# A change to a kernel

A Trainium2 kernel in raw Bass. Each change is traced through the code before it is run; then its result is given, and at the end why.

## The reference

~~~python
import numpy as np
import jax
import jax.numpy as jnp
def _softmax(x, axis=-1):
    return jax.nn.softmax(x, axis=axis)
def _gelu(x):
    return jax.nn.gelu(x, approximate=True)
def _silu(x):
    return jax.nn.silu(x)
def _sigmoid(x):
    return jax.nn.sigmoid(x)
def _layernorm(x, axis=-1, eps=1e-05):
    m = jnp.mean(x, axis=axis, keepdims=True)
    v = jnp.var(x, axis=axis, keepdims=True)
    return (x - m) / jnp.sqrt(v + eps)
def _scatter_add(tgt, idx, src, axis=0):
    return tgt.at[idx].add(src)
def _segment_sum(src, seg, n):
    return jax.ops.segment_sum(src, seg, n)
kernel_name = 'mk_adaln_ffn_d1_seqx_r4_d3d012'
def setup_inputs(seed: int=0):
    np.random.seed(seed)
    _w = jnp.asarray
    def _rec_inputs():
        import jax
        import jax.numpy as jnp
        _rk = jax.random.key(seed)
        x = -1.394e-06 + 0.9999 * jax.random.normal(jax.random.fold_in(_rk, 1), (4, 512, 512), jnp.float32)
        _lenS = 512 - jax.random.randint(jax.random.fold_in(_rk, 7), (4,), 0, max(1, 512 // 4) + 1, jnp.int32)
        _lenS2 = 512 - jax.random.randint(jax.random.fold_in(_rk, 8), (4,), 0, max(1, 512 // 4) + 1, jnp.int32)
        cond_2048 = -0.00499425 + 1.0058 * jax.random.normal(jax.random.fold_in(_rk, 11), (4, 512), jnp.float32)
        return (x, cond_2048)
    x, cond_2048 = _rec_inputs()
    def _L0_cond_setup():
        import jax, jax.numpy as jnp
        import numpy as np
        B, T, D = (16, 128, 512)
        key = jax.random.key(seed)
        k0, k1, k2, k3 = jax.random.split(key, 4)
        scale = 1.0 / np.sqrt(D)
        return {'initial_state': jax.random.normal(k0, (B, D), jnp.float32), 'inputs': jax.random.normal(k1, (B, T, D), jnp.float32), 'W_ih': jax.random.normal(k2, (D, 3 * D), jnp.float32) * scale, 'W_hh': jax.random.normal(k3, (D, 3 * D), jnp.float32) * scale, 'b_ih': jnp.zeros((3 * D,), jnp.float32), 'b_hh': jnp.zeros((3 * D,), jnp.float32)}
    _L0_cond_all = _L0_cond_setup()
    _L0_cond_in = {k: v for k, v in _L0_cond_all.items() if k in ('W_ih', 'W_hh', 'b_ih', 'b_hh')}
    del _L0_cond_all
    def _L0_ffn_setup():
        import jax, jax.numpy as jnp
        import numpy as np
        B, T, D, E, H = (4, 512, 512, 4, 2048)
        TOPK = 2
        CAPACITY_FACTOR = 1
        key = jax.random.key(seed)
        k0, k1, k2, k3 = jax.random.split(key, 4)
        x = jax.random.normal(k0, (B, T, D), dtype=jnp.float32)
        Wg = jax.random.normal(k1, (D, E), dtype=jnp.float32) * 0.02
        bg = jnp.zeros((E,), dtype=jnp.float32)
        W1 = jax.random.normal(k2, (E, D, H), dtype=jnp.float32) * (1.0 / np.sqrt(D))
        W2 = jax.random.normal(k3, (E, H, D), dtype=jnp.float32) * (1.0 / np.sqrt(H))
        return {'x': x, 'Wg': Wg, 'bg': bg, 'W1': W1, 'W2': W2}
    _L0_ffn_all = _L0_ffn_setup()
    _L0_ffn_in = {k: v for k, v in _L0_ffn_all.items() if k in ('Wg', 'bg', 'W1', 'W2')}
    del _L0_ffn_all
    return {'x': x, 'cond_2048': cond_2048, 'L0_cond_W_ih': _L0_cond_in['W_ih'], 'L0_cond_W_hh': _L0_cond_in['W_hh'], 'L0_cond_b_ih': _L0_cond_in['b_ih'], 'L0_cond_b_hh': _L0_cond_in['b_hh'], 'L0_ffn_Wg': _L0_ffn_in['Wg'], 'L0_ffn_bg': _L0_ffn_in['bg'], 'L0_ffn_W1': _L0_ffn_in['W1'], 'L0_ffn_W2': _L0_ffn_in['W2']}
def reference(x, cond_2048, L0_cond_W_ih, L0_cond_W_hh, L0_cond_b_ih, L0_cond_b_hh, L0_ffn_Wg, L0_ffn_bg, L0_ffn_W1, L0_ffn_W2):
    import jax
    import jax.numpy as jnp
    def _L0_cond_ref(initial_state, inputs, W_ih, W_hh, b_ih, b_hh):
        import jax, jax.numpy as jnp
        import numpy as np
        B, T, D = (16, 128, 512)
        def cell(h, x):
            gi = x @ W_ih + b_ih
            gh = h @ W_hh + b_hh
            i_r, i_z, i_n = jnp.split(gi, 3, axis=-1)
            h_r, h_z, h_n = jnp.split(gh, 3, axis=-1)
            r = jax.nn.sigmoid(i_r + h_r)
            z = jax.nn.sigmoid(i_z + h_z)
            n = jnp.tanh(i_n + r * h_n)
            h_new = (1.0 - z) * n + z * h
            return (h_new, h_new)
        xs = jnp.swapaxes(inputs, 0, 1)
        _, hs = jax.lax.scan(cell, initial_state, xs)
        return jnp.swapaxes(hs, 0, 1)
    def _L0_ffn_ref(x, Wg, bg, W1, W2):
        import jax, jax.numpy as jnp
        import numpy as np
        B, T, D, E, H = (4, 512, 512, 4, 2048)
        TOPK = 2
        CAPACITY_FACTOR = 1
        Bq, Tq, Dq = x.shape
        N = Bq * Tq
        capacity = int(N * CAPACITY_FACTOR / E)
        flat_x = x.reshape(N, Dq)
        logits = flat_x @ Wg + bg
        top_vals, top_idx = jax.lax.top_k(logits, TOPK)
        sparse = jnp.full_like(logits, -jnp.inf)
        sparse = sparse.at[jnp.arange(N)[:, None], top_idx].set(top_vals)
        probs = jax.nn.softmax(sparse, axis=-1)
        out = jnp.zeros_like(flat_x)
        for i in range(E):
            assigned = (top_idx == i).any(axis=-1)
            score = jnp.where(assigned, probs[:, i], -jnp.inf)
            sel_p, sel_idx = jax.lax.top_k(score, capacity)
            p = jnp.where(jnp.isfinite(sel_p), sel_p, 0.0)[:, None]
            tok = flat_x[sel_idx]
            h = jax.nn.gelu(tok @ W1[i], approximate=False)
            y = h @ W2[i] * p
            out = out.at[sel_idx].add(y)
        return out.reshape(Bq, Tq, Dq)
    x = x + _L0_ffn_ref(_L0_cond_ref(cond_2048, x, L0_cond_W_ih, L0_cond_W_hh, L0_cond_b_ih, L0_cond_b_hh), L0_ffn_Wg, L0_ffn_bg, L0_ffn_W1, L0_ffn_W2)
    return x
_drawn_inputs = setup_inputs
def setup_inputs(seed=0):
    import zlib
    import numpy as np
    out = dict(_drawn_inputs(seed))
    spreads = {'L0_cond_b_ih': (0.0, 0.1), 'L0_cond_b_hh': (0.0, 0.1), 'L0_ffn_bg': (0.0, 0.1)}
    factors = {'cond_2048': 3.948}
    for name, (base, spread) in spreads.items():
        noise = np.random.default_rng([zlib.crc32(name.encode()), seed]).standard_normal(out[name].shape)
        drawn = base * np.exp(spread * noise) if base else spread * noise
        out[name] = jnp.asarray(drawn.astype(out[name].dtype))
    for name, factor in factors.items():
        out[name] = (out[name] * factor).astype(out[name].dtype)
    return out
~~~

## The kernel

This version passes the check below. Parts that the changes do not touch are left out, as marked.

~~~python
from contextlib import ExitStack
import numpy as np
import concourse.bass as bass
from concourse import mybir
ALU = mybir.AluOpType
ACT = mybir.ActivationFunctionType
AX = mybir.AxisListType
RMAX = bass.bass_isa.ReduceOp.max
F32 = mybir.dt.float32
F16 = mybir.dt.float16
BF16 = mybir.dt.bfloat16
I32 = mybir.dt.int32
P = 128
SEG = 16
BURN = 8
ROUGH = 20
FILLED = 24
TOL = float(2.0 ** -30)
SCALE_TO = 10
HIDDEN_TO = float(2.0 ** -16)
# ... lines 21 to 27 stand in the diff
    CAP = N // E
    L = T // SEG
    COLS = NB * SEG
    KD = D // P
# ... lines 32 to 34 left out
    ROW = D + E
    GCOLS = 512
    NC_ = N // GCOLS
    STEPS_C = GCOLS // COLS
    NCAND = 2 ** SEARCH_BITS
    GI_RING = 3
    assert 2 * COLS == P and KD == 4 and NC_ == 4 and STEPS_C == BURN == 8 and NG == 4 and E == 4
    with ExitStack() as ctx:
        def sb(name, shape, dt=F32):
            return ctx.enter_context(nc.sbuf_tensor(name, shape, dt))
        def sem(name):
            return ctx.enter_context(nc.semaphore(name))
        ps = ctx.enter_context(nc.psum_tensor("ps", [P, 8, 512], F32))
        big = sb("big", [P, 3 * KD * N])
        wa = sb("wa", [P, KD * H])
        wb = sb("wb", [P, KD * 3 * D])
        hx = sb("hx", [P, (L + 1) * KD * COLS])
        gi = big[:, :].rearrange("p (n j g c) -> p n j g c", n=NC_, j=KD, g=3)
        CHUNK_GI = 3 * KD * GCOLS
        gi_rz = big[:, :].bitcast(F16).rearrange("p (n j q) -> p n j q", n=NC_, j=KD)[:, :, :, 0:4 * GCOLS].rearrange(
            "p n j (i g c) -> p n j i g c", i=2, g=2)
        WM = KD * H
        w_parts = {W1: big[:, 0:WM].bitcast(F16).rearrange("p (i m) -> p i m", i=2),
                   W2: big[:, WM:2 * WM].bitcast(F16).rearrange("p (i m) -> p i m", i=2)}
        w1p = w_parts[W1].rearrange("p i (k h) -> p i k h", k=KD)
        w2p = w_parts[W2].rearrange("p i (k d) -> p i k d", k=KH)
        hid = big[:, 2 * WM:3 * WM].bitcast(F16).rearrange("p (i k c) -> p i k c", i=2, k=KH)
# ... lines 62 to 70 left out
        whh_parts = wa[:, 0:KD * 3 * D].bitcast(F16).rearrange("p (k i m) -> p k i m", k=KD, i=2)
        wih_parts = wb[:, :].bitcast(F16).rearrange("p (i k m) -> p i k m", i=2, k=KD)
        x_first = wa[:, KD * 3 * D:KD * 4 * D].rearrange("p (k c) -> p k c", k=KD)
        xT = hx[:, 0:KD * N].rearrange("p (n k c) -> p n k c", n=NC_, k=KD)
        x_parts = hx[:, 0:KD * N].bitcast(F16).rearrange("p (n i k c) -> p n i k c", n=NC_, i=2, k=KD)
# ... lines 76 to 79 left out
        y = hx[:, NG * ROW:NG * (ROW + D)].rearrange("p (g d) -> p g d", g=NG)
        hid_full = hx[:, NG * (ROW + D):NG * (ROW + D) + HID_RING * CAP].rearrange("p (m c) -> p m c", m=HID_RING)
        tokT = hx[:, NG * (ROW + D) + HID_RING * CAP:NG * (ROW + D) + HID_RING * CAP + KD * CAP].bitcast(F16).rearrange(
            "p (i k c) -> p i k c", i=2, k=KD)
        rows_sb = big[:, WM:2 * WM].rearrange("p (n d) -> p n d", d=D)
        gone = [KD * 3 * D]
# ... lines 86 to 88 left out
        rz = gru_tmp(2 * KD * COLS).rearrange("p (j g c) -> p j g c", j=KD, g=2)
        rn = gru_tmp(KD * COLS).rearrange("p (j c) -> p j c", j=KD)
        cand_in = gru_tmp(KD * COLS).rearrange("p (j c) -> p j c", j=KD)
        cand = gru_tmp(KD * COLS).rearrange("p (j c) -> p j c", j=KD)
        zh = gru_tmp(KD * COLS).rearrange("p (j c) -> p j c", j=KD)
# ... lines 94 to 100 left out
        ocand = sb("ocand", [P, KD, COLS])
        ocand_s = ocand[:, :, :].rearrange("p j (b s) -> p j b s", s=SEG)
        halves = sb("halves", [P, 2, KD, 2, COLS], F16)
        halves_s = halves[:, :, :, :, :].rearrange("p d k i (b s) -> p d k i b s", s=SEG)
        diag = sb("diag", [P, P], BF16)
        carried = sb("carried", [P, 2, KD, COLS])
        assert later[0] <= 3 * KD * N
        ident = sb("ident", [P, P])
        ones = sb("ones", [P, P])
        onesb = sb("onesb", [P, P], BF16)
        before = sb("before", [P, P], BF16)
# ... lines 112 to 114 left out
        bhh = sb("bhh", [P, 12])
# ... lines 116 to 127 left out
        slots = gi_full[:, 0:2, :].rearrange("p r c -> p (r c)").bitcast(F16).rearrange("p (n c) -> p n c", n=NT)
        sq = sb("sq", [P, KD * H // GCOLS])
        first_w1 = ((3, 0, gi_full[:, :, :].rearrange("p r c -> p (r c)")),
                    (3, GI_RING * GCOLS, carried[:, :, :, :].rearrange("p i k c -> p (i k c)"))) + tuple(
# ... lines 132 to 136 left out
        chunk_peak = sb("chunk_peak", [P, 4])
        x_peak = sb("x_peak", [P, 6])
        hid_scale = sb("hid_scale", [P, 1])
        un_hid_in = sb("un_hid_in", [P, 1])
# ... lines 141 to 147 stand in the diff
        lg = sb("lg", [P, NT, E])
        earlier = sb("earlier", [P, E, E])
        rank = sb("rank", [P, NT, E])
        lmax = sb("lmax", [P, NT])
# ... lines 152 to 154 left out
        steps_i = sb("steps_i", [P, SEARCH_PASSES, NCAND], I32)
        trial = sb("trial", [P, E, NCAND], I32)
# ... lines 157 to 166 left out
        slot_no = sb("slot_no", [P, P], F16)
# ... lines 168 to 170 left out
        in_group = sb("in_group", [P, E, NT, NG], F16)
        tok_group = sb("tok_group", [P, E, NT, NG], F16)
        tok_id = sb("tok_id", [P, NT], F16)
        idx = sb("idx", [P, NG], I32)
        idx_out = sb("idx_out", [P, NG], I32)
        p_out = sb("p_out", [P, NG])
        wg_s = sb("wg_s", [P, KD, E])
        wg_parts = sb("wg_parts", [P, KD, 2 * E], F16)
        same32 = sb("same32", [P, P])
        un_lg = sb("un_lg", [P, 1])
        lg_ps = ps[:, 4, 0:L * 2 * E].rearrange("p (l e) -> p l e", l=L)
        lg_sum = ps[:, 4, L * 2 * E:2 * L * 2 * E].rearrange("p (l e) -> p l e", l=L)
        lg_again = ps[:, 5, 0:NT * E].rearrange("p (n e) -> p n e", n=NT)
        gate_ps = ps[:, 0:4, 0:3 * COLS].rearrange("p j (g c) -> p j g c", g=3)
# ... lines 185 to 191 stand in the diff
        S = {name: sem(name) for name in names}
        S["stage_loaded"] = [sem(f"stage_loaded_{c}") for c in range(4)]
        S["wih_loaded"] = [sem(f"wih_loaded_{g}") for g in range(3)]
        W1_PIECES = tuple((n, at) for n in FIRST_ORDER for at in range(0, first_w1[n][2].shape[1], GCOLS))
# ... lines 196 to 201 left out
        whh_src = w_hh.rearrange("(k p) m -> p k m", p=P)
        wih_src = w_ih.rearrange("(k p) m -> p k m", p=P)
        w_src = {W1: w1.rearrange("e (c p) h -> e p c h", p=P),
                 W2: w2.rearrange("e (c k p) d -> e p c k d", p=P, c=CHUNKS)}
        rows_dst = hs_rows.rearrange("(c n v) d -> v c n d", v=2, c=COLS)
# ... lines 207 to 231 left out
        GI_TO = float(2.0 ** -16)
        BIAS_TO = float(2.0 ** -8)
# ... lines 234 to 255 left out
        def _(sp):
            for k in range(2):
                sp.dma_start(x_first[:, 2 * k:2 * k + 2, :], x_t[:, CHUNK_ORDER[0], 2 * k:2 * k + 2, :]
# ... lines 259 to 262 left out
            for n in range(1, NC_ - 1):
                sp.dma_start(xT[:, n, :, :], x_t[:, CHUNK_ORDER[n], :, :]).then_inc(S["x_loaded"][n - 1], 16)
# ... lines 265 to 279 left out
            sp.wait_ge(S["gru_over"], 1)
# ... lines 281 to 293 left out
            for q in range(NT // ROW_GROUP):
                ns = slice(q * ROW_GROUP, (q + 1) * ROW_GROUP)
                sp.wait_ge(S["rows_copied"], (q + 1) * ROW_GROUP)
                for v in range(2):
                    sp.dma_start(rows_dst[v, :, ns, 0:D], rows_sb[v * COLS:(v + 1) * COLS, ns, :]).then_inc(S["rows_stored"], 16)
                if q == 0:
                    sp.wait_ge(S["probs_in"], 1)
                    for v in range(2):
                        sp.dma_start(rows_dst[v, :, :, D:ROW], prob[v * COLS:(v + 1) * COLS, :, :]
                                     ).then_inc(S["probs_stored"], 16)
# ... lines 304 to 308 left out
            sp.wait_ge(S["rows_stored"], 32 * (NT // ROW_GROUP))
            sp.wait_ge(S["probs_stored"], 32)
            sp.wait_ge(S["scattered"], 16 * NG * E)
        @block.tensor
        def _(pe):
# ... lines 314 to 348 left out
            def unit(h, j, k, src, products, stop):
                for w in products:
                    for g in range(3):
                        mm = pe.matmul(gate_ps[:, j, g, :], whh_parts[:, k, w, (4 * g + j) * P:(4 * g + j + 1) * P],
                                       halves[:, src, k, h, :], start=False,
                                       stop=(stop and w == products[-1]), skip_group_check=True)
                if stop:
                    mm.then_inc(S["gates_mm"], 1)
            def inject(j, c, cols, parts, steps):
                pe.wait_ge(S["rn_done"], steps + j + 1)
# ... lines 359 to 364 stand in the diff
                    mm = pe.matmul(lg_ps[:, l, :], halves[:, i % 2, k, :, :].rearrange("p i c -> p (i c)"), wg_parts[:, k, :],
                                   start=(k == 0), stop=(k == KD - 1), skip_group_check=True)
                return mm
            def place(i):
                return (i // STEPS_C + CHUNK_ORDER[0]) % NC_, slice(i % STEPS_C * COLS, (i % STEPS_C + 1) * COLS)
# ... lines 370 to 380 left out
            def gates(src, c, cols, base, low_base, steps):
                seen = set()
                done = dict.fromkeys(range(KD), 0)
                for h, j, k in ORDER:
# ... lines 385 to 387 left out
                    if (h, k) not in seen:
                        seen.add((h, k))
# ... lines 390 to 392 left out
                            by = LOW_BY[k]
                            pe.wait_ge(S["low_ready" if by == "P" else "last_low_ready"],
                                       low_base + LOW_BY[:k].count(by) + 1)
                    done[j] += 1
# ... lines 397 to 402 stand in the diff
                gates_rough(i % 2, i)
            pe.wait_ge(S["whh_ready"], WHH_PIECES)
            for i in range(ROUGH, FIRST + L):
                if i < FILLED:
# ... lines 407 to 413 left out
                if i > FIRST:
                    if i == FIRST + 1:
                        pe.wait_ge(S["wg_split"], 1)
# ... lines 417 to 420 left out
            logits(FIRST + L).then_inc(S["lg_mm"], 1)
            def run(base, low_base, steps):
                for c in range(NC_):
                    with pe.Fori(0, STEPS_C // 2) as i:
                        for u in range(2):
                            done = KD * STEPS_C * c + 4 * u
                            gates(u, c, bass.ds(2 * COLS * i + u * COLS, COLS), base + 8 * i + done,
                                  low_base + 8 * i + done, steps + 8 * i + done)
            def any_apart(count):
                pe.wait_ge(S["worst_ready"], count)
                pe.matmul(ps[0:1, 7, 511:512], worst[:, 2:3], ones[:, 0:1], start=True, stop=True).then_inc(S["worst_mm"], 1)
            def states_of(n, k):
                return hs[:, k, 2 * n + 1:2 * n + 3, :].rearrange("p l c -> p (l c)")
            def turn_rows(n):
                if n >= 4:
                    pe.wait_ge(S["rows_copied"], n - 3)
                for k in range(KD):
                    mm = pe.transpose(ps[:, n % 4, k * P:(k + 1) * P], states_of(n, k), ident[:, :])
                mm.then_inc(S["turned"], 1)
            pe.wait_ge(S["lg_kept"], 1)
            pe.matmul(lg_sum, same32[:, :], lg_halves, start=True, stop=True, skip_group_check=True).then_inc(S["lg_mm"], 1)
# ... lines 442 to 445 left out
            with pe.If(more > 0):
# ... lines 447 to 459 left out
                mm.then_inc(S["lg_mm"], 1)
# ... lines 461 to 469 left out
            pe.wait_ge(S["gru_over"], 1)
# ... lines 471 to 542 left out
            pe.wait_ge(S["group_made"], 1)
            token_list(0)
            pe.wait_ge(S["rows_copied"], NT)
# ... lines 546 to 552 left out
        def _(act):
            for k in range(2):
                act.dma_start(wih_sb[:, 2 * k:2 * k + 2, 0:D], wih_src[:, 2 * k:2 * k + 2, 0:D]
                              ).then_inc(S["first_loaded"][k], 16)
# ... lines 557 to 562 stand in the diff
            act.activation(worst[:, 3:4], ones[:, 0:1], ACT.Sigmoid).then_inc(S["tables"], 1)
            act.wait_ge(S["tables"], 1)
            act.wait_ge(S["bias_ready"], 1)
            def wih_high(k):
                act.activation(wih_parts[:, HIGH, k, :], wih_sb[:, k, :], ACT.Copy,
                               scale=scale[:, WIH:WIH + 1]).then_inc(S["wih_high"], 1)
            def whh_high(k):
# ... lines 570 to 589 left out
            def first_tile(m):
                keep_tile(m, gi_scale[:, 0:1], gates_scale[:, 0:1])
# ... lines 592 to 613 left out
            def step(base):
                def sig(j):
                    act.wait_ge(S["gates_mm"], base + j + 1)
                    act.activation(rz[:, j, :, :], gate_ps[:, j, 0:2, :], ACT.Sigmoid,
# ... lines 618 to 629 left out
            for i in range(FIRST + L):
                step(KD * i)
                if i in SQUARES_AT:
                    part, at = W1_PIECES[SQUARES_AT[i]]
                    act.wait_ge(S["first_w1_loaded"][SQUARES_AT[i]], 16)
                    act.activation(square, first_w1[part][2][:, at:at + GCOLS], ACT.Square,
                                   accum_out=sq[:, SQUARES_AT[i]:SQUARES_AT[i] + 1]).then_inc(S["sq_done"], 1)
# ... lines 637 to 646 left out
            def exponents(count):
                act.wait_ge(S["exp_in"], count)
                act.activation(prob[:, :, :], lg[:, :, :], ACT.Exp).then_inc(S["exp_done"], 1)
            act.activation(worst[:, 3:4], ones[:, 0:1], ACT.Exp).then_inc(S["tables"], 1)
            act.wait_ge(S["lg_mm"], 1)
            act.copy(lg_halves, lg_ps[:, :, :]).then_inc(S["lg_kept"], 1)
# ... lines 653 to 656 left out
            with act.If(more > 0):
# ... lines 658 to 663 left out
                act.activation(worst[:, 3:4], ones[:, 0:1], ACT.Exp).then_inc(S["tables"], 1)
                exponents(2)
            def copy_rows(n):
                act.wait_ge(S["turned"], n + 1)
                act.copy(rows_sb[:, n, :], ps[:, n % 4, :]).then_inc(S["rows_copied"], 1)
# ... lines 669 to 712 left out
        def _(pool):
# ... lines 714 to 720 left out
            pool.affine_select(out=columns, in_=columns, compare_op=ALU.is_ge, fill=1.0, base=-COLS,
                               pattern=[[0, 2], [-1, COLS]], channel_multiplier=1).then_inc(S["pool_consts"], 1)
            pool.wait_ge(S["pool_consts"], 3)
            pool.memset(before[0:COLS, :], 0.0).then_inc(S["pool_consts"], 1)
            pool.wait_ge(S["pool_consts"], 4)
            pool.affine_select(out=columns[0:COLS], in_=columns[0:COLS], compare_op=ALU.is_ge, fill=1.0, base=0,
                               pattern=[[0, 2], [-1, COLS]], channel_multiplier=1).then_inc(S["consts_pool"], 1)
# ... lines 728 to 747 left out
            for v in range(2):
                pool.affine_select(out=both, in_=both, compare_op=ALU.not_equal, fill=1.0, base=-v * COLS,
                                   pattern=[[0, 2], [-1, COLS]], channel_multiplier=1).then_inc(S["orders_made"], 1)
# ... lines 751 to 758 left out
            pool.tensor_tensor(warm[:, :], ones[:, 0:1], ones[:, 0:1], ALU.mult).then_inc(S["warmed"], 1)
            def step(before, after, dst, base, low):
                def carry(j):
# ... lines 762 to 764 left out
                    pool.tensor_tensor(zh[:, j, :], rz[:, j, 1, :], before(j), ALU.mult).then_inc(S["zh_done"], 1)
# ... lines 766 to 776 left out
            def held(i):
                if i < ROUGH:
                    return lambda j: halves[:, i % 2, j, HIGH, :]
                if i < FIRST:
                    return lambda j: carried[:, i % 2, j, :]
# ... lines 782 to 806 left out
            def gather(e):
                pool.wait_ge(S["idx_ready"], e + 1)
                pool.sem_inc(S["pool_waited"], 1)
                for g in range(NG):
                    pool.indirect_dma_start(
                        out=tokrow[:, g, :], out_offset=None, in_=hs_rows,
                        in_offset=bass.IndirectOffsetOnAxis(ap=idx[:, g:g + 1], axis=0)).then_inc(S["gathered"][g], 16)
            def scatter(e, g):
                pool.wait_ge(S["y_ready"], NG * e + g + 1)
                pool.sem_inc(S["pool_waited"], 1)
                pool.indirect_dma_start(
                    out=out.rearrange("b t d -> (b t) d"),
                    out_offset=bass.IndirectOffsetOnAxis(ap=idx_out[:, g:g + 1], axis=0),
                    in_=y[:, g, :], in_offset=None, compute_op=ALU.add).then_inc(S["scattered"], 16)
            pool.wait_ge(S["rows_stored"], 32 * (NT // ROW_GROUP))
            pool.wait_ge(S["probs_stored"], 32)
# ... lines 823 to 832 left out
                scatter(e, 2)
                peak_of(W2, 2 * e + 3)
                scatter(e, 3)
            for g in range(NG):
                scatter(E - 1, g)
        @block.vector
# ... lines 839 to 844 stand in the diff
            dve.memset(halves[:, 0, :, :, :], 0.0).then_inc(S["high_ready"], KD)
            dve.sem_inc(S["rn_done"], KD)
            for i in range(SEARCH_PASSES):
                shift = SEARCH_BITS * (SEARCH_PASSES - 1 - i)
                for c in range(NCAND):
                    ins = dve.memset(steps_i[:, i, c:c + 1], c << shift)
            ins.then_inc(S["steps_made"], 1)
            dve.wait_ge(S["steps_made"], 1)
            link_n = [0]
            def link(ins):
                link_n[0] += 1
                ins.then_inc(S["chain"], 1)
                dve.wait_ge(S["chain"], link_n[0])
            def pow2(cols):
                link(dve.tensor_scalar(peak_all[:, cols], peak_all[:, cols], 1e-30, None, ALU.max))
                link(dve.tensor_scalar(unscale[:, cols].bitcast(I32), peak_all[:, cols].bitcast(I32), 0x7F800000, None,
                                       ALU.bitwise_and))
                dve.tensor_scalar(scale[:, cols].bitcast(I32), unscale[:, cols].bitcast(I32), -1.0,
                                  float((254 + SCALE_TO) << 23), ALU.mult, ALU.add)
                link(dve.tensor_scalar(unscale[:, cols].bitcast(I32), unscale[:, cols].bitcast(I32),
                                       -float(SCALE_TO << 23), None, ALU.add))
            def peak_of(dst, src, axes=AX.XY):
                link_n[0] += 1
                dve.tensor_reduce(dst, src, axes, ALU.max, apply_absolute_value=True).then_inc(S["chain"], 1)
            for k in range(2):
                dve.wait_ge(S["first_loaded"][k], 32)
                peak_of(x_peak[:, k:k + 1], x_first[:, 2 * k:2 * k + 2, :])
                peak_of(chunk_peak[:, k:k + 1], wih_sb[:, 2 * k:2 * k + 2, 0:D])
            dve.wait_ge(S["wih_loaded"][1], 16)
            peak_of(chunk_peak[:, 2:3], wih_sb[:, :, D:2 * D])
            dve.wait_ge(S["small_loaded"], 16 * 5)
            dve.tensor_tensor(bsum[:, 0:8], bih[:, 0:8], bhh[:, 0:8], ALU.add)
            dve.tensor_copy(bsum[:, 8:12], bih[:, 8:12]).then_inc(S["bias_ready"], 1)
            dve.wait_ge(S["bias_ready"], 1)
            dve.tensor_reduce(peak[:, BIAS:BIAS + 1], bsum[:, 0:8], AX.X, ALU.max, apply_absolute_value=True)
            dve.tensor_reduce(peak[:, WG:WG + 1], wg_sb[:, :, :], AX.XY, ALU.max, apply_absolute_value=True)
            dve.wait_ge(S["wih_loaded"][2], 16)
            peak_of(chunk_peak[:, 3:4], wih_sb[:, :, 2 * D:3 * D])
# ... lines 883 to 889 left out
            dve.tensor_reduce(peak[:, XS:XS + 1], x_peak[:, :], AX.X, ALU.max)
            link(dve.tensor_reduce(peak[:, WIH:WIH + 1], chunk_peak[:, :], AX.X, ALU.max))
            dve.sem_inc(S["peak_ready"], 1)
            dve.tensor_reduce(peak[:, STATE:STATE + 1], h0[:, :, :], AX.XY, ALU.max, apply_absolute_value=True)
# ... lines 894 to 899 left out
            pow2(slice(WIH, XS + 1))
# ... lines 901 to 910 left out
            def rz_low(t):
                c, m = TILES[t]
                dve.wait_ge(S["gi_high"], rz_count(t + 1))
                dve.tensor_tensor(gi_rz[:, c, m % 4, LOW, m // 4, :], gi_full[:, rz_count(t) % GI_RING, :],
                                  gi_rz[:, c, m % 4, HIGH, m // 4, :], ALU.subtract).then_inc(S["gi_low"], 1)
            def wih_low(k):
                dve.wait_ge(S["wih_high"], k + 1)
                dve.scalar_tensor_tensor(wih_parts[:, LOW, k, :], wih_sb[:, k, :], scale[:, WIH:WIH + 1],
                                         wih_parts[:, HIGH, k, :], ALU.mult, ALU.subtract).then_inc(S["wih_split"], 1)
            def x_low(qk):
                q, k = qk
                dve.wait_ge(S["x_high"], KD * q + k + 1)
                dve.scalar_tensor_tensor(x_parts[:, q, LOW, k, :], xT[:, q + 1, k, :],
                                         scale[:, XS:XS + 1],
                                         x_parts[:, q, HIGH, k, :], ALU.mult, ALU.subtract).then_inc(S["x_split"], 1)
            for k in range(KD):
                dve.wait_ge(S["whh_loaded"][k], 16)
                ins = dve.tensor_reduce(chunk_peak[:, k:k + 1], whh_sb[:, k, :], AX.X, ALU.max, apply_absolute_value=True)
            link(ins)
            link(dve.tensor_reduce(peak[:, WHH:WHH + 1], chunk_peak[:, :], AX.X, ALU.max))
            link(dve.tensor_scalar(peak[:, STATE:STATE + 1], peak[:, STATE:STATE + 1], 1.0, None, ALU.max))
            dve.sem_inc(S["peak_ready"], 1)
            rz_low(0)
            dve.wait_ge(S["consts_pool"], 1)
            dve.wait_ge(S["peak_known"], 2)
            pow2(slice(WHH, STATE + 1))
# ... lines 937 to 943 stand in the diff
            rz_low(1)
            wih_low(1)
            rz_low(2)
            link(dve.tensor_scalar(un_gi[:, :], un_gi[:, :], gates_scale[:, 0:1], None, ALU.mult))
# ... lines 948 to 954 left out
            link(dve.tensor_scalar(diag[:, :], ident[:, :], un_gi[:, 0:1], 1.0 / GI_TO, ALU.mult, ALU.mult))
            dve.sem_inc(S["diag_ready"], 1)
            dve.sem_inc(S["gi_known"], 1)
            rz_low(4)
# ... lines 959 to 964 stand in the diff
                dve.wait_ge(S["whh_high"], k + 1)
                dve.scalar_tensor_tensor(whh_parts[:, k, LOW, cols], whh_sb[:, k, cols], scale[:, WHH:WHH + 1],
                                         whh_parts[:, k, HIGH, cols], ALU.mult, ALU.subtract).then_inc(S["whh_ready"], 1)
            def split_wg(_):
                dve.wait_ge(S["orders_made"], 5)
                dve.tensor_copy(same32[:, :], same[:, :])
                pow2(slice(WG, WG + 1))
# ... lines 972 to 974 left out
                dve.tensor_tensor(wg_parts[:, :, E:2 * E], wg_s[:, :, :], wg_parts[:, :, 0:E], ALU.subtract
                                  ).then_inc(S["wg_split"], 1)
            def w1_peak(_):
                dve.wait_ge(S["sq_done"], len(W1_PIECES))
                dve.tensor_reduce(peak[:, W1:W1 + 1], sq[:, :], AX.X, ALU.max).then_inc(S["w_peak"], 1)
            def step(gi_n, after, src, base, low, moved=False, ahead=(), between=()):
# ... lines 981 to 985 left out
                else:
                    old = lambda a, j: a[:, j, :]
                    ocand_, zh_ = ocand, zh
# ... lines 989 to 996 stand in the diff
                def one_less_z(j):
                    dve.wait_ge(S["tanh_done"], base + j + 1)
                    dve.scalar_tensor_tensor(ocand[:, j, :], rz[:, j, 1, :], -1.0, cand[:, j, :],
                                             ALU.add, ALU.mult).then_inc(S["ocand_done"], 1)
                def blend(j):
                    dve.wait_ge(S["zh_done"], base + j + 1)
                    dve.wait_ge(S["ocand_done"], base + j + 1)
                    dve.scalar_tensor_tensor(high_of(j), old(ocand_, j), neg_scale[:, 0:1], old(zh_, j),
                                             ALU.mult, ALU.add).then_inc(S["high_ready"], 1)
                def keep_state(j):
                    dve.scalar_tensor_tensor(after(j), old(ocand_, j), neg_scale[:, 0:1], old(zh_, j),
                                             ALU.mult, ALU.add).then_inc(S["state_done"], 1)
# ... lines 1009 to 1017 left out
                def low_part(j):
                    dve.wait_ge(S["state_done"], base + (j + 1 - KD * (ROUGH - 1)))
                    whole = hs[:, j, 0, :] if moved else after(j)
                    dve.tensor_tensor(halves[:, dst, j, LOW, :], whole, halves[:, dst, j, HIGH, :], ALU.subtract
# ... lines 1022 to 1038 left out
            def shift(count, ends, starts, starts_all):
                for k in range(KD):
                    ins = dve.tensor_copy(starts(k), ends(k))
                ins.then_inc(S["start_saved"], 1)
# ... lines 1043 to 1046 left out
                dve.tensor_tensor(halves[:, 0, :, LOW, :], starts_all, halves[:, 0, :, HIGH, :],
                                  ALU.subtract).then_inc(S["start_saved"], 1)
# ... lines 1049 to 1054 left out
            for i in range(FIRST + L):
                q, s = divmod(i, STEPS_C)
                c, cols = (q + CHUNK_ORDER[0]) % NC_, slice(s * COLS, (s + 1) * COLS)
# ... lines 1058 to 1113 left out
            def ranks(link):
# ... lines 1115 to 1121 left out
                dve.tensor_tensor(lg[:, :, :], lg[:, :, :], lmax[:, :].unsqueeze(2).to_broadcast([P, NT, E]),
                                  ALU.subtract).then_inc(S["exp_in"], 1)
# ... lines 1124 to 1126 left out
            def relink(ins):
                relinked[0] += 1
                ins.then_inc(S["rechain"], 1)
# ... lines 1130 to 1132 left out
            dve.wait_ge(S["lg_mm"], 2)
            parts = lg_sum[:, :, :].rearrange("p (n v) (q e) -> p v n e q", v=2, q=2)
            for v in range(2):
                on = slice(v * COLS, (v + 1) * COLS)
                ins = dve.tensor_reduce(lg[on, :, :], parts[on, v, :, :, :], AX.X, ALU.add)
# ... lines 1138 to 1143 left out
            with dve.If(more > 0):
# ... lines 1145 to 1154 left out
                dve.wait_ge(S["lg_mm"], 3)
                dve.wait_ge(S["exp_done"], 1)
                relink(dve.tensor_copy(lg[:, :, :], lg_again[:, :, :]))
                ranks(relink)
                dve.wait_ge(S["exp_done"], 2)
            dve.sem_inc(S["gru_over"], 1)
# ... lines 1161 to 1165 left out
            def chunk_max(which, c, order):
                dve.wait_ge(S["stage_loaded"][c], 16 * order)
                dve.tensor_reduce(chunk_peak[:, c:c + 1], stage[:, c * CHUNK:(c + 1) * CHUNK], AX.X, ALU.max,
                                  apply_absolute_value=True).then_inc(S["chunk_peaks"], 1)
            def whole_max(which, order):
                dve.wait_ge(S["chunk_peaks"], CHUNKS * order)
                dve.tensor_reduce(peak[:, which:which + 1], chunk_peak[:, :], AX.X, ALU.max).then_inc(S["w_peak"], 1)
            def root_of_peak():
# ... lines 1174 to 1177 left out
                dve.tensor_scalar(peak_all[:, col].bitcast(I32), peak_all[:, col].bitcast(I32), 0x7F800000, None,
                                  ALU.bitwise_and).then_inc(S["root"], 1)
                dve.wait_ge(S["root"], 2)
                dve.tensor_scalar(peak_all[:, col].bitcast(I32), peak_all[:, col].bitcast(I32), 0.5, float(127 << 22),
                                  ALU.mult, ALU.add).then_inc(S["root"], 1)
                dve.wait_ge(S["root"], 3)
            def set_scale(which, order):
# ... lines 1185 to 1188 left out
                dve.tensor_scalar(unscale[:, col].bitcast(I32), peak_all[:, col].bitcast(I32), 0x7F800000, None,
                                  ALU.bitwise_and).then_inc(S["prep"], 1)
# ... lines 1191 to 1193 left out
                dve.tensor_scalar(unscale[:, col].bitcast(I32), unscale[:, col].bitcast(I32),
                                  -float(SCALE_TO << 23), None, ALU.add).then_inc(S["prep"], 1)
# ... lines 1196 to 1207 left out
            def w_low(which, c, order):
                dve.wait_ge(S["w_high"], CHUNKS * order + c + 1)
                cols = slice(c * CHUNK, (c + 1) * CHUNK)
                dve.scalar_tensor_tensor(w_parts[which][:, LOW, cols], stage[:, cols], scale[:, which:which + 1],
                                         w_parts[which][:, HIGH, cols], ALU.mult, ALU.subtract).then_inc(S["w_low"], 2)
            dve.wait_ge(S["exp_done"], 1)
# ... lines 1214 to 1218 left out
            dve.sem_inc(S["probs_in"], 1)
            PIECE = GCOLS // 2
            FIRST_PIECES = tuple((n, at) for n, (c, start, src) in enumerate(first_w1) for at in range(0, src.shape[1], PIECE))
            def first_low(i):
# ... lines 1223 to 1226 left out
                dve.scalar_tensor_tensor(w1p[:, LOW, c, cols], src[:, at:at + PIECE], scale[:, W1:W1 + 1],
                                         w1p[:, HIGH, c, cols], ALU.mult, ALU.subtract).then_inc(S["first_low"], 1)
            base = link_n[0]
            def search(i, work):
# ... lines 1231 to 1245 left out
                dve.tensor_reduce(thr[:, :], keep[:, :, :], AX.X, ALU.max).then_inc(S["chain"], 1)
# ... lines 1247 to 1261 left out
            with nc.allow_low_precision(reason="counts of at most 16"):
                dve.tensor_reduce(gt_sum[:, :], gt[:, :, :], AX.X, ALU.add).then_inc(S["sums_ready"], 1)
            with nc.allow_low_precision(reason="counts of at most 16"):
                dve.tensor_reduce(eq_sum[:, :], eqp[:, :, NT:2 * NT], AX.X, ALU.add).then_inc(S["sums_ready"], 1)
# ... lines 1266 to 1270 left out
            with nc.allow_low_precision(reason="counts of at most 16"):
                dve.tensor_reduce(sel_sum[:, :], selp[:, :, NT:2 * NT], AX.X, ALU.add).then_inc(S["sums_ready"], 1)
# ... lines 1273 to 1284 left out
            def make_groups():
                link(dve.tensor_tensor(in_group[:, :, :, :], group[:, :, :].unsqueeze(3).to_broadcast([P, E, NT, NG]),
                                       group_no[:, :].unsqueeze(1).unsqueeze(1).to_broadcast([P, E, NT, NG]), ALU.is_equal))
                dve.tensor_tensor(tok_group[:, :, :, :], in_group[:, :, :, :],
                                  tok_id[:, :].unsqueeze(1).unsqueeze(3).to_broadcast([P, E, NT, NG]), ALU.mult
                                  ).then_inc(S["group_made"], 1)
# ... lines 1291 to 1293 left out
            def tokens_low(e):
                for g in range(NG):
                    dve.wait_ge(S["tok_high"], NG * e + g + 1)
                    dve.tensor_tensor(tokT[:, LOW, :, g * P:(g + 1) * P],
                                      ps[:, 4 + g, :].rearrange("p (k c) -> p k c", k=KD),
                                      tokT[:, HIGH, :, g * P:(g + 1) * P], ALU.subtract).then_inc(S["tokT_ready"], 1)
# ... lines 1300 to 1304 left out
            def hidden_low(e, m):
                dve.wait_ge(S["hid_high"], KH * e + m + 1)
                dve.scalar_tensor_tensor(hid[:, LOW, m, :], hid_full[:, m % HID_RING, :], hid_scale[:, 0:1],
                                         hid[:, HIGH, m, :], ALU.mult, ALU.subtract).then_inc(S["hid_ready"], 1)
# ... lines 1309 to 1368 left out
def laid_out(inputs):
    x = np.asarray(inputs['x'])
    nb, t, d = x.shape
    kd, steps = d // P, t // SEG
    x_t = x.reshape(nb * SEG, steps, kd, P).transpose(3, 2, 1, 0).reshape(P, kd, -1, 512).transpose(0, 2, 1, 3)
    return {
        'x': x,
        'x_t': x_t,
        'cond_t': np.asarray(inputs['cond_2048']).reshape(nb, kd, P).transpose(2, 1, 0),
        'w_ih': inputs['L0_cond_W_ih'],
# ... lines 1379 to 1384 stand in the diff
        'w2': inputs['L0_ffn_W2'],
    }
def kernel(**inputs):
    import concourse.bacc as bacc
# ... lines 1389 to 1391 left out
    for name, a in laid_out(inputs).items():
        a = np.ascontiguousarray(a)
        arrays[f"in_{name}"] = a
        args.append(nc.dram_tensor(f"in_{name}", a.shape, mybir.dt.from_np(a.dtype), kind="ExternalInput").ap())
    shape = inputs['x'].shape
    experts = inputs['L0_ffn_Wg'].shape[1]
    hs_rows = nc.dram_tensor("hs_rows", (shape[0] * shape[1], shape[2] + experts), F32, kind="Internal").ap()
    out = nc.dram_tensor("out_0", shape, F32, kind="ExternalOutput").ap()
    gru_moe(nc, *args, hs_rows, out)
    r = run_bass_kernel_spmd(nc, [arrays], core_ids=[0])
    return r.results[0]["out_0"]
~~~

## The check

Each version is built for the chip and then run in the instruction-level simulator with its race detector on. The run must end, and the outputs must be finite and agree with the reference within bounds. A version can fail by a data race, a semaphore race, a deadlock, NaN or inf, wrong values, a read of memory that it has not written, or a refusal by the build. The simulator fills memory that was never written with NaN and refuses most reads of bytes that still belong to an earlier tile. The race detector takes semaphore waits and drains, with what follows from them, as order. Queue order serves between TensorE's matmuls and transposes, except in the row-tile case below; on another engine it does not order a compute instruction's write after an earlier compute instruction's read, whatever the distance. It also counts as data races, when nothing orders them, two engines on one PSUM bank and 32-partition quadrant, reads included; two matmuls from different row tiles of one tiling mode into one bank and quadrant; and two Pool instructions in which different Q7 cores both read or both write the same 16 partitions, the cores being counted from each operand's start partition. A wait on an engine's compute instruction covers its earlier compute instructions. Most reads of SBUF or PSUM bytes last written under another tensor's name are refused, padding included.

## Change 1, to the kernel above

~~~diff
--- before.py
+++ after.py
@@ -21,7 +21,7 @@
 WHH, STATE, W1, W2, WIH, XS, BIAS, WG = range(8)
 SEARCH_BITS = 3
 SEARCH_PASSES = 10
-def gru_moe(nc, x, x_t, cond_t, w_ih, w_hh, b_ih, b_hh, wg, bg, w1, w2, hs_rows, out):
+def gru_moe(nc, x, x_t, cond_t, w_ih, w_hh, b_ih, b_hh, b_hn, wg, bg, w1, w2, hs_rows, out):
     NB, T, D = x.shape
     N = NB * T
     E, _, H = w1.shape
@@ -141,7 +141,10 @@
         un_y = sb("un_y", [P, 1])
         un_gates = sb("un_gates", [P, 1])
         gates_scale = sb("gates_scale", [P, 1])
-        bhn_s = sb("bhn_s", [P, KD])
+        bhn_row = carried[0:COLS, :, :, :].rearrange("p d k c -> p (d k c)")
+        bhn_parts = sb("bhn_parts", [COLS, D], F16)
+        ones16 = sb("ones16", [COLS, COLS], F16)
+        ROW_OF = (0, 32)
         neg_scale = sb("neg_scale", [P, 1])
         worst = sb("worst", [P, 4])
         flag = sb("flag", [P, SEG + 1], I32)
@@ -185,7 +188,7 @@
         names = """small_loaded out_init consts_pool consts_dve bias_ready
              gi_mm gi_high gi_low gi_kept diag_ready sig_done gates_known gi_known x_known wih_high wih_split whh_high x_high x_split peak_ready peak_known chain whh_ready zh_done warmed high_ready state_done low_ready last_low_ready gates_mm rn_done
             candin_ready tanh_done ocand_done start_saved check_a worst_ready worst_mm flag_ready
-            gru_over turned wg_split lg_mm lg_kept sq_done probs_in probs_stored group_made rows_copied rows_stored steps_made exp_in exp_done
+            gru_over turned bhn_loaded bhn_split wg_split lg_mm lg_kept sq_done probs_in probs_stored group_made rows_copied rows_stored steps_made exp_in exp_done
             above_ready chunk_peaks total_mm masks_ready sums_ready eq_mm sel_ready pos_mm pos_ready slots_ready list_mm idx_ready
             tok_turned tokT_ready ffn1_mm hid_ready ffn2_mm y_ready scattered latched w_peak w_peak_all w_scaled w_high w_low prep hid_made hid_high y_scaled tok_high
             tables again orders_made first_high first_low root rechain sp_waited pool_waited dve_waited pe_waited act_waited pool_consts""".split()
@@ -359,6 +362,8 @@
                 for part in parts:
                     pe.matmul(gate_ps[:, j, 0:2, :], diag[:, :], gi_rz[:, c, j, part, :, cols],
                               start=(part == HIGH), stop=False, skip_group_check=True)
+                pe.matmul(gate_ps[:, j, 2, :], bhn_parts[:, j * P:(j + 1) * P], ones16[:, :], start=False, stop=False,
+                          skip_group_check=True)
             def logits(i):
                 l = i - FIRST - 1
                 for k in range(KD):
@@ -397,6 +402,7 @@
                     unit(h, j, k, src, (HIGH, LOW) if h == HIGH else (HIGH,), done[j] == 2 * KD)
             fill(0, PREFILL)
             pe.wait_ge(S["diag_ready"], 1)
+            pe.wait_ge(S["bhn_split"], 1)
             pe.wait_ge(S["whh_high"], KD)
             pe.wait_ge(S["gi_kept"], 12)
             for i in range(ROUGH):
@@ -557,6 +563,8 @@
             act.dma_start(bih[:, :], b_ih).then_inc(S["small_loaded"], 16)
             act.dma_start(bhh[:, :], b_hh).then_inc(S["small_loaded"], 16)
             act.dma_start(h0[:, :, :], cond_t).then_inc(S["small_loaded"], 16)
+            for row in ROW_OF:
+                act.dma_start(bhn_row[row:row + 1, :], b_hn).then_inc(S["bhn_loaded"], 16)
             act.dma_start(wg_sb[:, :, :], wg).then_inc(S["small_loaded"], 16)
             act.dma_start(bg_sb[:, :], bg.rearrange("(o e) -> o e", o=1).to_broadcast([P, E])).then_inc(S["small_loaded"], 16)
             act.wait_ge(S["consts_dve"], 1)
@@ -839,6 +847,8 @@
         def _(dve):
             dve.memset(ones[:, :], 1.0).then_inc(S["consts_dve"], 1)
             dve.memset(onesb[:, :], 1.0)
+            dve.memset(ones16[:, :], 1.0)
+            dve.memset(bhn_parts[:, :], 0.0)
             dve.memset(flag[:, :], 0)
             dve.memset(eqp[:, :, 0:NT], 0.0)
             dve.memset(selp[:, :, 0:NT], 0.0)
@@ -937,7 +947,6 @@
             dve.tensor_tensor(un_gates[:, :], unscale[:, WHH:WHH + 1], unscale[:, STATE:STATE + 1], ALU.mult)
             link(dve.tensor_tensor(gates_scale[:, :], scale[:, WHH:WHH + 1], scale[:, STATE:STATE + 1], ALU.mult))
             dve.tensor_scalar(neg_scale[:, :], scale[:, STATE:STATE + 1], -1.0, None, ALU.mult)
-            dve.tensor_scalar(bhn_s[:, :], bhh[:, 8:12], gates_scale[:, 0:1], None, ALU.mult)
             link(dve.tensor_scalar(bsum_g[:, :], bsum[:, :], gates_scale[:, 0:1], None, ALU.mult))
             dve.sem_inc(S["gates_known"], 1)
             wih_low(0)
@@ -959,6 +968,13 @@
             for m in range(ACT_HIGHS, 8):
                 rz_high(m)
                 rz_low(m)
+            dve.wait_ge(S["bhn_loaded"], 32)
+            for row in ROW_OF:
+                one = slice(row, row + 1)
+                ins = dve.tensor_scalar(bhn_parts[one, :], bhn_row[one, :], gates_scale[one, 0:1], None, ALU.mult)
+            link(ins)
+            dve.scalar_tensor_tensor(bhn_parts[one, :], bhn_row[one, :], gates_scale[one, 0:1], bhn_parts[one, :],
+                                     ALU.mult, ALU.subtract).then_inc(S["bhn_split"], 1)
             def whh_low(n):
                 k, g = divmod(n, 3)
                 cols = slice(g * D, (g + 1) * D)
@@ -989,8 +1005,7 @@
                     high_of = lambda j: halves[:, dst, j, HIGH, :]
                 def reset(j):
                     dve.wait_ge(S["sig_done"], base + j + 1)
-                    dve.scalar_tensor_tensor(rn[:, j, :], gate_ps[:, j, 2, :], bhn_s[:, j:j + 1], rz[:, j, 0, :],
-                                             ALU.add, ALU.mult).then_inc(S["rn_done"], 1)
+                    dve.tensor_tensor(rn[:, j, :], gate_ps[:, j, 2, :], rz[:, j, 0, :], ALU.mult).then_inc(S["rn_done"], 1)
                 def candidate_in(j):
                     dve.wait_ge(S["rn_done"], base + (KD + j + 1))
                     dve.tensor_tensor(cand_in[:, j, :], rn[:, j, :], gi_n(j), ALU.add).then_inc(S["candin_ready"], 1)
@@ -1379,6 +1394,7 @@
         'w_hh': inputs['L0_cond_W_hh'],
         'b_ih': np.asarray(inputs['L0_cond_b_ih']).reshape(-1, P).T,
         'b_hh': np.asarray(inputs['L0_cond_b_hh']).reshape(-1, P).T,
+        'b_hn': np.asarray(inputs['L0_cond_b_hh'])[2 * d:].reshape(1, -1),
         'wg': np.asarray(inputs['L0_ffn_Wg']).reshape(kd, P, -1).transpose(1, 0, 2),
         'bg': inputs['L0_ffn_bg'],
         'w1': inputs['L0_ffn_W1'],
~~~

### Trace

1. The hunks, in diff order.
- The signature gains `b_hn` after `b_hh`.
- `bhn_s` [128,4] goes. In come `bhn_row`, a view of `carried` on partitions 0..63; `bhn_parts` [64,512] F16; `ones16` [64,64] F16; `ROW_OF=(0,32)`.
- New semaphores are `bhn_loaded` and `bhn_split`.
- `inject` gains a matmul into `gate_ps[:, j, 2, :]`, in bank j.
- PE gains a wait on `bhn_split` before the rough loop.
- ACT's queue gains two row DMAs.
- DVE gains two memsets.
- DVE loses the `bhn_s` product.
- DVE gains the high/low split after the `rz_high`/`rz_low` loop.
- `reset` becomes a plain product.
- `laid_out` gains `b_hn`.

2. Argument order. `laid_out` places `'b_hn'` between `'b_hh'` and `'wg'`, and the signature has `b_hh, b_hn, wg`. The array is `[2*d:]` reshaped to (1,512). The view `bhn_row` has 2*4*64 = 512 columns. Shapes agree.

3. Does each byte of the matmul operands have a writer? `memset(bhn_parts, 0.0)` covers all 64 rows; rows 0 and 32 are rewritten later. `ones16` is fully set. PE reads both only after `bhn_split`, whose incrementing instruction follows both memsets on DVE, so the wait covers them. `bhn_row` rows 0 and 32 are written by DMA through `carried` itself, so the tensor name matches. Only those two rows are read.

4. Can the DMA wait be met early? Two DMAs each add 16, and `dve.wait_ge(S["bhn_loaded"], 32)` needs the whole of both. The Trainium skill's DMA page warns that intermediate values tell nothing; 32 is the full count, so both rows have landed.

5. Does reusing `carried` race? Its first printed use as state is for steps from `ROUGH` = 20 (`held` returns `carried` from there to `FIRST`). A later write to it follows a gate matmul, which PE issues after `bhn_split`; the last DVE read of `bhn_row` carries that increment. The writers wait through `gates_mm` and `sig_done`, so they are behind it. The first-W1 load into `carried` has its issuing lines left out, but the pieces are squared during the recurrence and the buffer is live until `FIRST`, so the passing load must already be late.

6. The split's own ordering. The row 0 and row 32 products write `bhn_parts`; `link(ins)` waits on the row 32 product, and a wait on an engine's compute instruction covers its earlier compute instructions. The following `scalar_tensor_tensor` has `one` left at slice(32,33), reads row 32 of `bhn_parts` and overwrites it elementwise. `gates_scale` was linked long before. All inputs start at partition 32, in one quadrant, so the DVE hang rule is not in play.

7. Is the matmul legal and correctly summed? Stationary is [64,128] F16, moving is [64,64] F16, output is [128,64] fp32 in one bank. Each column receives row 0 + row 32, that is high + low. For `start=False`: the diag matmul with `start=(part == HIGH)` is issued first and clears the bank's bits over all four quadrants, so columns of g=2 are clear; the bias overwrites and the `unit` products add. TensorE writes land in program order. K=64 is a different tiling mode from 128 rows, and the rule printed for row tiles concerns one mode.

8. `reset` now takes one PSUM input and one SBUF input, which is legal. Bias inside PSUM at `gates_scale`, then times r, equals the old (gate + `bhn_s`) * r. The algebra holds.

9. Could the new wait deadlock? DVE's split follows the `rz` loop up to m = 7, which needs PE's first-chunk tiles up to m = 7; PE issues those before the wait. PE already waits there for `gi_kept` 12. The body of `fill` is left out, but no printed line makes DVE, before the split, need a rough step from PE. No cycle shows.

10. Range: does `gates_scale * b_hn` fit F16? `bhn_s` was a default-F32 tile; `bhn_parts` is F16, whose largest finite value is 65504. `pow2` makes scale bits `(254 + 10) << 23` minus the peak's exponent bits, hence scale = 2^(10 − floor(log2 peak)).
- WHH: `W_hh` is normal / sqrt(512), deviation 0.0442, with 786432 draws; the largest is near 4.9 deviations, about 0.217. The floor is −3, so the scale is 2^13.
- STATE: `cond_2048` has deviation 1.0058 * 3.948 ≈ 3.97 over 2048 draws, with a peak near 14; the `max` with 1.0 leaves it. The floor is 3, so the scale is 2^7 (2^6 if the peak passes 16).
- `gates_scale` = 2^20, or 2^19.

11. The bias itself. `spreads` gives `L0_cond_b_hh` a base of 0.0 and spread 0.1, so it is 0.1 * noise, not zero. With 2^20 a typical entry of 0.1 becomes 104858, above 65504; every entry beyond 0.0625 in magnitude overflows, roughly half of 512. With 2^19 the threshold is 0.125, still about a fifth of the entries. The other F16 paths guard against this: `GI_TO` = 2^-16 and `diag` with `1.0 / GI_TO` in BF16 bring gate inputs back up after F16 storage. The new product has no such factor, and `ones16` is 1.0, so nothing rescales.

12. Following it onward. Take b = 0.1: row 0 high = inf. Row 32 is first inf, then 104858 − inf = −inf. The matmul sums inf * 1 + (−inf) * 1 = NaN over all 64 columns of that gate row. `reset` multiplies NaN by r, then candidate, tanh and state follow. Were the cast to clamp at 65504 instead, high = 65504 and low = 39354 would sum correctly for this entry, and entries up to about 0.125 would survive at 2^20; larger ones would be finite but wrong. The Trainium skill does not say that the VectorE output conversion clamps, and IEEE half precision gives inf.

13. SBUF growth is 1024 + 128 − 16 = 1136 bytes per partition; the total cannot be formed with lines left out.

14. Weighing. Orders, shapes and the accumulation flags close. The F16 overflow in the `bhn_parts` product occurs on every schedule, at the first split, before any rough step, and becomes NaN in the first n-gate. The forecast is inf or NaN on the way; finite wrong values would be the result only if the conversion clamps.

Verdict before the run: it produces NaN or inf (chance of passing: 5 in 100).

### Result

The version produced NaN or inf.

~~~text
NonfiniteError: bhn_parts has 271 nonfinite elements, 52.9296875%
~~~

## Trying a fix

Steps 10 and 11 found this. The 271 nonfinite elements are 52.93% of one 512-entry `bhn_parts` row, matching step 11's threshold 0.0625 at 2^20. The repair must shrink the bias before its F16 cast and restore it exactly in the matmul; `BIAS_TO` and `ones16` supply both.

~~~diff
--- before.py
+++ after.py
@@ -848,5 +848,5 @@
             dve.memset(ones[:, :], 1.0).then_inc(S["consts_dve"], 1)
             dve.memset(onesb[:, :], 1.0)
-            dve.memset(ones16[:, :], 1.0)
+            dve.memset(ones16[:, :], 1.0 / BIAS_TO)
             dve.memset(bhn_parts[:, :], 0.0)
             dve.memset(flag[:, :], 0)
@@ -970,4 +970,8 @@
                 rz_low(m)
             dve.wait_ge(S["bhn_loaded"], 32)
+            for row in ROW_OF:
+                one = slice(row, row + 1)
+                ins = dve.tensor_scalar(bhn_row[one, :], bhn_row[one, :], BIAS_TO, None, ALU.mult)
+            link(ins)
             for row in ROW_OF:
                 one = slice(row, row + 1)
~~~

At 2^20 an entry of 0.1 is stored near 410, and overflow needs a bias near 16. 256 is exact in F16 and restores the scale in PSUM, while high plus low keep about 22 bits. Both in-place products are linked before their readers. No space is added; one more `chain` count is. The remaining risks are left-out uses of that count or of `carried`, and the 64-row matmul beside the 128-row ones, which the first fault may have hidden. Chance of passing: 79 in 100.

The patched version passed the check.

The pass confirms that the shrunken products stay finite and that 256 in `ones16` restores them within the bounds; the patched version was not run on a chip. The patch cures the fault and keeps the whole change. The race risks that the forecast named for `carried` and the 64-row matmul did not show. `BIAS_TO` is fixed, so the guard against overflow still depends on `gates_scale` and the bias. The added `link` is needed order, since the split reads the row scaled in place.

## Why change 1 failed

The deciding rule is the F16 limit of 65504 applied to the product after its full power-of-two scale. It comes from the declared dtype and the arithmetic of `pow2`. Before the change, `bhn_s` held the same product in default F32 and no F16 operand carried it. A chip would be harmed too (not run): infinity minus infinity gives NaN, and even a clamping conversion would leave high plus low at most 131008, too small for biases beyond about 0.125.

The trace in hindsight. The forecast before the run was right. Steps 10 and 11 decided it and hold: `gates_scale` of 2^20, an F16 destination and biases of spread 0.1. The result settles the alternative 2^19 in step 10: about a fifth of 512 would be near 108, far from the count reported, so 2^20 held. It also settles the clamping doubt of step 12 for the simulator, not for the chip. The NaN in the first n-gate was never reached, because the stop came at `bhn_parts`. Step 5 on the first-W1 load and step 9 on the body of `fill` rested on left-out lines, and step 7 partly guessed at the tiling mode. None of these bore on the first outcome, and the patched version, which keeps those lines, passed.

To carry over. When a product that lived in F32 is moved into an F16 matmul operand, multiply the real scale factor by the largest magnitude that the input can take and compare the result with 65504; a high/low split does not rescue a high part that overflows.
